# A change to a kernel

A Trainium2 kernel in raw Bass. Each change is traced through the code before it is run; then its result is given, and at the end why.

## The inputs

From the reference program:

~~~python
kernel_name = 'mk_macaron_d1_jaxref_r8_7f8258'
~~~

The reference program's inputs, by name, type and shape:

~~~text
L0_attn_x: float32 [8, 512, 128]
L0_attn_Wq: float32 [128, 1024]
L0_attn_Wk: float32 [128, 1024]
L0_attn_Wv: float32 [128, 1024]
L0_attn_Wo: float32 [1024, 128]
L0_ffn_gate_weight: float32 [32, 128]
L0_ffn_gate_bias: float32 [32]
L0_ffn_w_gate: float32 [32, 128, 64]
L0_ffn_w_up: float32 [32, 128, 64]
L0_ffn_w_down: float32 [32, 64, 128]
L0_ffn_shared_w_gate: float32 [128, 64]
L0_ffn_shared_w_up: float32 [128, 64]
L0_ffn_shared_w_down: float32 [64, 128]
L0_ffn_anchor_w_gate: float32 [16, 128, 32]
L0_ffn_anchor_w_up: float32 [16, 128, 32]
L0_ffn_anchor_w_down: float32 [16, 32, 128]
~~~

## The kernel

This version passes the check below. Parts that the changes do not touch are left out, as marked.

~~~python
from contextlib import ExitStack
import numpy as np
import concourse.bass as bass
from concourse import mybir
ALU = mybir.AluOpType
ACT = mybir.ActivationFunctionType
AX = mybir.AxisListType
F32 = mybir.dt.float32
F32R = mybir.dt.float32r
BF16 = mybir.dt.bfloat16
U32 = mybir.dt.uint32
P = 128
TB = 4
CH = TB * P
E, G, TOPK, MI = 32, 4, 6, 64
EG = E // G
L, AI = 16, 32
ROWS = 64
HT = (E * MI + L * AI + MI + P - 1) // P
H, DK = 16, 64
# ... lines 21 to 27 left out
GT = HT // CONV_GROUPS
def constants():
    ident = np.eye(P, dtype=np.float32)
    sel = np.zeros((P, HT, P), np.float32)
    for row in range(HT * P):
        if row < E * MI:
            src = row // MI
        elif row < E * MI + L * AI:
# ... lines 36 to 38 left out
        sel[src, row // P, row % P] = 1.0
        sel[ROWS + src, row // P, row % P] = 1.0
# ... lines 41 to 43 left out
    small = np.concatenate([ident, mask, iota.reshape(P, -1), tie.reshape(P, -1)], 1)
    return small.astype(np.float32), sel.reshape(P, -1)
def build(nc, x_in, wg_in, wu_in, wd_in, gate_in, bias_in, wqT_in, wkT_in, wvT_in, wo_in,
# ... lines 47 to 49 left out
    NC = T // CH
    HC = HT * P
    ctx = ExitStack()
    with ctx:
        def sb(name, shape, dt=F32):
            return ctx.enter_context(nc.sbuf_tensor(name, shape, dt))
# ... lines 56 to 58 left out
        ident = small[:, 0:P]
# ... lines 60 to 62 left out
        ident_bf, mask_bf = half[:, 0:P], half[:, P:2 * P]
        sel = sb("sel", [P, HC], F32R)
        gate_w = sb("gate_w", [P, E])
        bias = sb("bias", [P, E])
        wg = [sb(f"wg_{n}", [P, HC], F32R) for n in ("hi", "lo")]
        wu = [sb(f"wu_{n}", [P, HC], F32R) for n in ("hi", "lo")]
        wd = [sb(f"wd_{n}", [P, HC], F32R) for n in ("hi", "lo")]
# ... lines 70 to 72 left out
        mh = [sb(f"m_{n}", [P, H * P], F32R) for n in ("hi", "lo")]
        bh = sb("b_h", [P, H * P])
        x = sb("x", [P, NT, P])
        bn = sb("bn", [P, TB, 6])
        mean_var = sb("mean_var", [P, TB, 2])
        mean = sb("mean", [P, NT])
        var_eps = sb("var_eps", [P, NT])
# ... lines 80 to 90 stand in the diff
        t2 = [sb(f"t2_{i}", [P, TB * G, 2]) for i in range(4)]
        t1 = [sb(f"t1_{i}", [P, TB * G, 1]) for i in range(4)]
        gscore = sb("gscore", [P, TB * G, 1])
        gcmp = [sb(f"gcmp_{i}", [P, TB, G, G]) for i in range(3)]
# ... lines 95 to 103 left out
        wsum = sb("wsum", [P, TB, 1])
        wsum_e = sb("wsum_e", [P, TB, 1])
        wrec = sb("wrec", [P, TB, 1])
        wfac = sb("wfac", [P, TB, 1])
# ... lines 108 to 120 stand in the diff
        ffn_f = prob[:, :, :].rearrange("p a b -> p (a b)")
        silu = [ffn_f[:, i * CH:(i + 1) * CH] for i in (0, 1)]
        z = [ffn_f[:, i * CH:(i + 1) * CH] for i in (2, 3, 4)]
        NZ = 5
        pT_flat = [t[:, :, :].rearrange("p a b -> p (a b)") for t in pT]
# ... lines 126 to 132 stand in the diff
            gate_up_ps spread_ps silu_done gated_done z_done z_hi z_lo down_ps
            y_evac yT_ps x_added
            mb_ps mb_hi mb_lo zeroed
            a_xn a_xT_ps a_xT_sb a_xT_hi a_xT_lo a_xres a_xn_hi a_xn_lo
            yh_ps yh_hi yh_lo s_ps max_done exp_done rec_done norm_done
            pT_ps pT_hi pT_lo ctx_ps ctx_sb out_ps out_added stored""".split()
# ... lines 139 to 141 left out
        block = ctx.enter_context(nc.Block())
        def f32(ap):
            return ap.bitcast(F32)
        def mm3(pe, o, w, m, start, stop):
# ... lines 146 to 151 stand in the diff
            return g * HT + (j - 1 if j > 1 else -j)
        def part_slot(j):
            return j % 4 if j < HT - 1 else 4
        def part_slot_free(g, j):
            return tiles(g, j) - (HT if j == HT - 1 else 4 if j > 3 else 5)
        ROUTE = 40
        def weight_heads(k):
            k %= H // TB
            return [(k // 2) * 2 * TB + 2 * i + k % 2 for i in range(TB)]
# ... lines 161 to 166 stand in the diff
                cols = slice(k * GT * P, (k + 1) * GT * P)
                for w, src in enumerate((wg_in, wu_in, wd_in)):
                    sp.dma_start(stage[:, k % 2, w, :], src[:, cols]).then_inc(w_loads[k], 16)
            sp.dma_start(small[:, :], small_in).then_inc(s["consts_loaded"], 16)
            sp.dma_start(gate_w[:, :], gate_in).then_inc(s["consts_loaded"], 16)
            sp.dma_start(bias[:, :], bias_in.partition_broadcast(P)).then_inc(s["consts_loaded"], 16)
            for c in range(NC):
                sp.dma_start(x[:, c * TB:(c + 1) * TB, :],
                             x_in[c * CH:(c + 1) * CH, :].rearrange("(t p) d -> p t d", p=P)) \
# ... lines 176 to 185 left out
            with sp.Fori(0, NC) as c:
                sp.wait_ge(s["x_added"], (c + NC) + 1)
                sp.dma_start(out[bass.ds(c * CH, CH), :].rearrange("(t p) d -> p t d", p=P),
                             x[:, bass.ds(c * TB, TB), :]).then_inc(s["stored"], 16)
            sp.wait_ge(s["stored"], 16 * NC)
        @block.tensor
        def _(pe):
            def to_columns(dst, src, n=TB):
                for t in range(n):
                    m = pe.transpose(dst[:, t * P:(t + 1) * P], src[:, t, :], ident)
                return m
            def prep_xT(g):
# ... lines 198 to 204 stand in the diff
                m.then_inc(s["logits_ps"], 1)
            def prep_cwT(g):
                pe.wait_ge(s["route"], (g + 1) * ROUTE)
# ... lines 208 to 231 stand in the diff
                c = slice(j * P, (j + 1) * P)
                mm3(pe, psY[:, :], [w[:, c] for w in wd], [zp[0][part_slot(j)], zp[1][part_slot(j)]],
                    j == 0, j == HT - 1).then_inc(s["down_ps"], 1)
            def post_yT(g):
                pe.wait_ge(s["y_evac"], g + 1)
                to_columns(psM, yT.rearrange("p (t d) -> p t d", t=TB)).then_inc(s["yT_ps"], 1)
            def ffn_chunk(g, first, last, setup=False):
                for j in range(HT):
# ... lines 240 to 242 left out
                    if j == 2 and not last:
                        prep_xT(g + 1)
                    if j == 4 and not last:
                        prep_logits(g + 1)
                    if j == 7 and not first:
                        if not last:
                            pe.wait_ge(s["sigmoid_done"], g + 2)
                        post_yT(g - 1)
                    if j == HT - 1 and not last:
# ... lines 252 to 255 left out
                        prep_cwT(g + 1)
# ... lines 257 to 260 left out
                    elif not first:
                        down(g - 1, HT - LAG + j, False)
            def ffn(g0):
                prep_xT(g0)
                prep_logits(g0)
                pe.wait_ge(s["sigmoid_done"], g0 + 1)
                prep_cwT(g0)
                if g0 == 0:
                    pe.wait_ge(s["sel_loaded"], 16)
                ffn_chunk(g0, True, False, setup=g0 == 0)
                with pe.Fori(g0 + 1, g0 + NC - 1) as g:
                    ffn_chunk(g, False, False)
                ffn_chunk(g0 + NC - 1, False, True)
                for j in range(HT - LAG, HT):
                    down(g0 + NC - 1, j, False)
                pe.wait_ge(s["x_added"], g0 + NC - 1)
                post_yT(g0 + NC - 1)
            def a_prep(b):
                pe.wait_ge(s["a_xn"], b + 1)
                to_columns(psYh, xn).then_inc(s["a_xT_ps"], 1)
# ... lines 281 to 311 stand in the diff
                for i, (kb, q) in enumerate(blocks):
                    o = q * (q + 1) // 2 * P + kb * P
                    m = pe.transpose(psPT[part][:, i * P:(i + 1) * P], prob[:, h % 2, o:o + P], ident)
                m.then_inc(s["pT_ps"], 1)
# ... lines 316 to 331 stand in the diff
                m = mm3(pe, psC[:, q0:CH], [t[:, kb, :] for t in xnp],
                        [t[:, h % 2, o:o + w] for t in pT], kb == 0, kb == 3)
                if kb == 3:
                    m.then_inc(s["ctx_ps"], 1)
            def head_out(b, h, first):
# ... lines 337 to 340 left out
                for t in range(TB):
                    m = pe.matmul(psO[:, t * P:(t + 1) * P], ctxT[:, h % 2, t * P:(t + 1) * P],
                                  bh[:, h * P:(h + 1) * P], start=(h == 0 and t == 0),
                                  stop=(h == H - 1 and t == TB - 1), skip_group_check=True)
                m.then_inc(s["out_ps"], 1)
            def attn_slot(b, sl, first, last):
                nxt = lambda k: (b, sl + k) if sl + k < H else (b + 1, sl + k - H)
                prv = lambda k: (b, sl - k) if sl >= k else (b - 1, sl - k + H)
                have_y = not (last and sl + 2 >= H)
                have_s = not (last and sl + 1 >= H)
# ... lines 351 to 384 stand in the diff
                    if k == 0:
                        pe.wait_ge(s["gated_done"], NC * HT)
                    if k > 1:
                        pe.wait_ge(s["mb_hi"], k - 1)
                        pe.wait_ge(s["mb_lo"], min(k - 1, H // TB))
                    for i in range(TB):
                        h = weight_heads(k)[i]
                        r = slice((h % 2) * DK, (h % 2) * DK + DK)
                        a, c = (0, 1) if k < H // TB else (2, 3)
                        m = pe.matmul(psG[k % 2][:, i * P:(i + 1) * P], attn_w[r, a, h // 2, :],
                                      attn_w[r, c, h // 2, :], start=True, stop=True,
                                      skip_group_check=True)
                    m.then_inc(s["mb_ps"], 1)
                pe.wait_ge(s["x_added"], NC)
                a_prep(0)
                pe.wait_ge(s["zeroed"], 1)
                pe.wait_ge(s["cw_const"], 1)
# ... lines 402 to 409 stand in the diff
                with pe.Fori(1, NC - 1) as b:
                    for sl in range(H):
                        attn_slot(b, sl, False, False)
                for sl in range(H):
                    attn_slot(NC - 1, sl, False, True)
                for kb in range(TB):
                    head_pv(NC - 1, H - 1, kb, False)
# ... lines 417 to 423 left out
        def _(act):
            def row_std(n):
                act.wait_ge(s["stat_bn"], n * NC)
# ... lines 427 to 449 stand in the diff
                    act.wait_ge(s["down_ps"], part_slot_free(g, j))
                nc.scalar.activation(zp[0][part_slot(j)], z[j % 3], ACT.Copy).then_inc(s["z_hi"], 1)
            def y_copy(g):
                act.wait_ge(s["down_ps"], tiles(g, HT - 1))
                nc.scalar.activation(yT, psY[:, :], ACT.Copy).then_inc(s["y_evac"], 1)
            def split_group_hi(k):
                act.wait_ge(w_loads[k], 48)
                c = slice(k * GT * P, (k + 1) * GT * P)
                for w, dst in enumerate((wg, wu, wd)):
                    nc.scalar.activation(dst[0][:, c], stage[:, k % 2, w, :], ACT.Copy) \
                        .then_inc(s["wsplit_hi"], 1)
            def ffn_chunk(g, first, last, setup=False):
                for j in range(HT):
                    if j == 3 and not last:
# ... lines 464 to 466 left out
                    if j == 5 and not last:
                        prep_sigmoid(g + 1)
                    act.wait_ge(s["gate_up_ps"], tiles(g, j))
                    if not (first and j < 2):
                        act.wait_ge(s["gated_done"], two_ago(g, j))
                    nc.scalar.activation(silu[j % 2], psG[j % 2][:, :], ACT.Silu) \
                        .then_inc(s["silu_done"], 1)
                    if j > 0:
                        z_hi(g, j - 1, first and (j - 1 < 4 or j == HT))
# ... lines 476 to 516 stand in the diff
                n = b * H + h
                act.wait_ge(s["pT_ps"], n * 3 + part + 1)
                if not early:
                    act.wait_ge(s["ctx_ps"], n - 1)
                o, w = ((0, 512), (640, 512), (1152, 256))[part]
                nc.scalar.activation(pT[0][:, h % 2, o:o + w], psPT[part][:, 0:w], ACT.Copy) \
                    .then_inc(s["pT_hi"], 1)
            def ctx_copy(b, h, early):
# ... lines 525 to 528 left out
                nc.scalar.activation(ctxT[:, h % 2, :], psC[:, :], ACT.Copy).then_inc(s["ctx_sb"], 1)
            def attn_slot(b, sl, first, last):
                nxt = lambda k: (b, sl + k) if sl + k < H else (b + 1, sl + k - H)
                prv = lambda k: (b, sl - k) if sl >= k else (b - 1, sl - k + H)
                have_y = not (last and sl + 2 >= H)
                have_s = not (last and sl + 1 >= H)
# ... lines 535 to 544 stand in the diff
                pT_hi(b, sl, 1, first and sl < 2)
                if have_s:
# ... lines 547 to 558 stand in the diff
                    src = psG[k % 2][:, :].rearrange("p (j d) -> p j d", d=P)
                    if k < H // TB:
                        nc.scalar.activation(head_columns(mh[0], k), src, ACT.Copy,
                                             scale=float(DK) ** -0.5).then_inc(s["mb_hi"], 1)
                    else:
# ... lines 564 to 571 stand in the diff
                y_hi(0, 1, True)
                for sl in range(H):
                    attn_slot(0, sl, True, False)
                with act.Fori(1, NC - 1) as b:
# ... lines 576 to 589 left out
        def _(dve):
            def finish_std(n):
                k = (n - 1) * 5
                dve.wait_ge(s["stat_act"], n)
                nc.vector.reciprocal(rstd0[:, :], std[:, :]).then_inc(s["stat_dve"], 1)
                dve.wait_ge(s["stat_dve"], k + 1)
                nc.vector.tensor_tensor(newton[:, :], rstd0[:, :], rstd0[:, :], ALU.mult) \
                    .then_inc(s["stat_dve"], 1)
                dve.wait_ge(s["stat_dve"], k + 2)
                nc.vector.tensor_tensor(newton[:, :], newton[:, :], var_eps[:, :], ALU.mult) \
                    .then_inc(s["stat_dve"], 1)
                dve.wait_ge(s["stat_dve"], k + 3)
                nc.vector.tensor_scalar(newton[:, :], newton[:, :], -0.5, 1.5, ALU.mult, ALU.add) \
                    .then_inc(s["stat_dve"], 1)
                dve.wait_ge(s["stat_dve"], k + 4)
                nc.vector.tensor_tensor(rstd[:, :], rstd0[:, :], newton[:, :], ALU.mult) \
                    .then_inc(s["stat_dve"], 1)
                dve.wait_ge(s["stat_dve"], k + 5)
            def chunk_stats(c, k):
                nc.vector.tensor_copy(pace[:, :], ident[:, 0:1])
                for t in range(TB):
                    m = nc.vector.bn_stats(bn[:, t, :], x[:, bass.ds(c * TB + t, 1), :]
# ... lines 612 to 614 left out
                nc.vector.tensor_copy(pace[:, :], ident[:, 0:1])
# ... lines 616 to 619 left out
                nc.vector.tensor_copy(mean[:, bass.ds(c * TB, TB)], mean_var[:, :, 0])
                nc.vector.tensor_scalar(var_eps[:, bass.ds(c * TB, TB)], mean_var[:, :, 1],
                                        EPS, None, ALU.add).then_inc(s["stat_bn"], 1)
            def normalise(c, done):
                for t in range(TB):
                    m = nc.vector.tensor_scalar(
                        xn[:, t, :], x[:, bass.ds(c * TB + t, 1), :].rearrange("p a d -> p (a d)"),
                        mean[:, bass.ds(c * TB + t, 1)], rstd[:, bass.ds(c * TB + t, 1)],
                        ALU.subtract, ALU.mult)
                m.then_inc(s[done], 1)
            def split_group_lo(k):
                c = slice(k * GT * P, (k + 1) * GT * P)
                for w, dst in enumerate((wg, wu, wd)):
                    dve.wait_ge(s["wsplit_hi"], k * 3 + w + 1)
                    nc.vector.tensor_tensor(dst[1][:, c], stage[:, k % 2, w, :], f32(dst[0][:, c]),
                                            ALU.subtract).then_inc(s["wsplit_lo"], 1)
            def step(ins):
                ins.then_inc(s["route"], 1)
            tt = nc.vector.tensor_tensor
            def route_scores(g):
                dve.wait_ge(s["sigmoid_done"], g + 1)
                step(tt(sc[:, :, :], score[:, :, :], bias[:, :].unsqueeze(1).broadcast_to([P, TB, E]),
                        ALU.add))
                dve.wait_ge(s["route"], g * ROUTE + 1)
                v = sc[:, :, :].rearrange("p t (a b) -> p (t a) b", a=G)
                step(tt(t4[0][:, :, :], v[:, :, 0:4], v[:, :, 4:8], ALU.max))
                step(tt(t4[1][:, :, :], v[:, :, 0:4], v[:, :, 4:8], ALU.min))
            def route_top2(g):
                hi, lo = t4
                dve.wait_ge(s["route"], g * ROUTE + 3)
                step(tt(t2[0][:, :, :], hi[:, :, 0:2], hi[:, :, 2:4], ALU.max))
                step(tt(t2[1][:, :, :], hi[:, :, 0:2], hi[:, :, 2:4], ALU.min))
                step(tt(t2[2][:, :, :], lo[:, :, 0:2], lo[:, :, 2:4], ALU.max))
                dve.wait_ge(s["route"], g * ROUTE + 6)
                step(tt(t2[3][:, :, :], t2[1][:, :, :], t2[2][:, :, :], ALU.max))
            def route_group_score(g):
                hi, lo = t2[0], t2[3]
                dve.wait_ge(s["route"], g * ROUTE + 7)
                step(tt(t1[0][:, :, :], hi[:, :, 0:1], hi[:, :, 1:2], ALU.max))
                step(tt(t1[1][:, :, :], hi[:, :, 0:1], hi[:, :, 1:2], ALU.min))
                step(tt(t1[2][:, :, :], lo[:, :, 0:1], lo[:, :, 1:2], ALU.max))
                dve.wait_ge(s["route"], g * ROUTE + 10)
                step(tt(t1[3][:, :, :], t1[1][:, :, :], t1[2][:, :, :], ALU.max))
                dve.wait_ge(s["route"], g * ROUTE + 11)
                step(tt(gscore[:, :, :], t1[0][:, :, :], t1[3][:, :, :], ALU.add))
            def route_group_rank(g):
# ... lines 666 to 669 left out
                step(tt(gcmp[0][:, :, :, :], other, own, ALU.is_gt))
                step(tt(gcmp[1][:, :, :, :], other, own, ALU.is_equal))
                dve.wait_ge(s["route"], g * ROUTE + 14)
                step(tt(gcmp[2][:, :, :, :], gcmp[1][:, :, :, :], tie, ALU.mult))
                dve.wait_ge(s["route"], g * ROUTE + 15)
                step(tt(gcmp[1][:, :, :, :], gcmp[0][:, :, :, :], gcmp[2][:, :, :, :], ALU.add))
            def route_mask(g):
                dve.wait_ge(s["route"], g * ROUTE + 16)
                step(nc.vector.tensor_reduce(grank[:, :, 0], gcmp[1][:, :, :, :]
                                             .rearrange("p t a b -> p (t a) b"), AX.X, ALU.add))
                dve.wait_ge(s["route"], g * ROUTE + 17)
                step(nc.vector.tensor_scalar(gpen[:, :, :], grank[:, :, :], 1.5, NEG,
                                             ALU.is_gt, ALU.mult))
                dve.wait_ge(s["route"], g * ROUTE + 18)
                step(tt(masked[:, :, :].rearrange("p t (a b) -> p (t a) b", a=G),
                        sc[:, :, :].rearrange("p t (a b) -> p (t a) b", a=G),
                        gpen[:, :, :].broadcast_to([P, TB * G, EG]), ALU.add))
            def route_topk(g):
                dve.wait_ge(s["route"], g * ROUTE + 19)
                nc.vector.tensor_copy(pace[:, :], ident[:, 0:1])
                for t in range(TB):
                    step(nc.vector.max(top[:, t, :], masked[:, t, :]))
            def route_places(g):
                dve.wait_ge(s["route"], g * ROUTE + 23)
                nc.vector.tensor_copy(pace[:, :], ident[:, 0:1])
# ... lines 695 to 698 left out
            def route_onehot(g):
                dve.wait_ge(s["route"], g * ROUTE + 28)
                step(tt(onehot[:, :, :, :], iota.unsqueeze(1).broadcast_to([P, TB, E, TOPK]),
                        topf[:, :, 0:TOPK].unsqueeze(2).broadcast_to([P, TB, E, TOPK]),
                        ALU.is_equal))
            def route_chosen(g):
                dve.wait_ge(s["route"], g * ROUTE + 29)
                step(nc.vector.tensor_reduce(chosen[:, :, :], onehot[:, :, :, :], AX.X, ALU.add))
                step(tt(anch[:, :, :], onehot[:, :, 0:E:2, 0], onehot[:, :, 1:E:2, 0], ALU.add))
            def route_weights(g):
                dve.wait_ge(s["route"], g * ROUTE + 31)
                step(tt(wts[:, :, :], chosen[:, :, :], score[:, :, :], ALU.mult))
                step(nc.vector.tensor_scalar(cw[:, :, E:E + L], anch[:, :, :], 0.05, None, ALU.mult))
                dve.wait_ge(s["route"], g * ROUTE + 33)
                step(nc.vector.tensor_reduce(wsum[:, :, 0], wts[:, :, :], AX.X, ALU.add))
                dve.wait_ge(s["route"], g * ROUTE + 34)
                step(nc.vector.tensor_scalar(wsum_e[:, :, :], wsum[:, :, :], 1e-20, None, ALU.add))
            def route_scale(g):
                dve.wait_ge(s["route"], g * ROUTE + 35)
                step(nc.vector.reciprocal(wrec[:, :, :], wsum_e[:, :, :]))
                dve.wait_ge(s["route"], g * ROUTE + 36)
                step(nc.vector.tensor_scalar(wfac[:, :, :], wrec[:, :, :], 0.1, None, ALU.mult))
                dve.wait_ge(s["route"], g * ROUTE + 37)
                step(tt(cw[:, :, 0:E], wts[:, :, :], wfac[:, :, :].broadcast_to([P, TB, E]), ALU.mult))
            def route_parts(g, first):
# ... lines 724 to 726 left out
                step(nc.vector.tensor_copy(cw2[:, :, 0:ROWS].bitcast(F32R), cw[:, :, :]))
                dve.wait_ge(s["route"], g * ROUTE + 39)
                step(tt(cw2[:, :, ROWS:], cw[:, :, :], cw2[:, :, 0:ROWS], ALU.subtract))
# ... lines 730 to 740 stand in the diff
                dve.wait_ge(s["yT_ps"], g + 1)
                tt(xs, xs, psM[:, :].rearrange("p (t d) -> p t d", t=TB), ALU.add) \
                    .then_inc(s["x_added"], 1)
# ... lines 744 to 746 left out
            def ffn_chunk(g, g0, first, last, before):
                for j in range(HT):
                    if j == 0 and not last:
                        dve.wait_ge(s["xT_ps"], g + 1)
                        normalise(g + 1 - g0, "xn_ready")
                    dve.wait_ge(s["silu_done"], tiles(g, j))
                    if not (first and j < 3):
                        dve.wait_ge(s["z_lo"], tiles(g, j) - 3)
# ... lines 755 to 760 stand in the diff
                        route_parts(g + 1, False)
# ... lines 762 to 775 stand in the diff
                ffn_chunk(g0 + NC - 1, g0, False, True, before)
                add_y(g0 + NC - 1, before)
            def a_rows(b, first):
                if not first:
                    dve.wait_ge(s["a_xT_ps"], b)
                    dve.wait_ge(s["a_xn_lo"], b)
                normalise(b, "a_xn")
# ... lines 783 to 794 stand in the diff
                    dve.wait_ge(s["ctx_ps"], b * H)
                nc.vector.tensor_copy(xnp[0][:, :, :], xn[:, :, :]).then_inc(s["a_xn_hi"], 1)
                dve.wait_ge(s["a_xn_hi"], b + 1)
                tt(xnp[1][:, :, :], xn[:, :, :], f32(xnp[0][:, :, :]), ALU.subtract) \
                    .then_inc(s["a_xn_lo"], 1)
            def y_lo(b, h):
                n = b * H + h
                dve.wait_ge(s["yh_hi"], n + 1)
                tt(yh[1][:, h % 2, :], psYh[:, :], f32(yh[0][:, h % 2, :]), ALU.subtract) \
# ... lines 804 to 811 stand in the diff
                dve.wait_ge(s["pT_hi"], n * 3 + part + 1)
# ... lines 813 to 828 stand in the diff
                xs = x[:, bass.ds(b * TB, TB), :]
                tt(xs, xs, psO[:, :].rearrange("p (t d) -> p t d", t=TB), ALU.add) \
                    .then_inc(s["out_added"], 1)
                dve.wait_ge(s["out_added"], b + 1)
                chunk_stats(b, b + 2 * NC)
            def attn_slot(b, sl, first, last):
                nxt = lambda k: (b, sl + k) if sl + k < H else (b + 1, sl + k - H)
                have_y = not (last and sl + 2 >= H)
# ... lines 837 to 864 stand in the diff
                    nc.vector.scalar_tensor_tensor(
                        out=head_columns(mh[1], k),
                        in0=psG[k % 2][:, :].rearrange("p (j d) -> p j d", d=P),
                        scalar=float(DK) ** -0.5, in1=f32(head_columns(mh[0], k)),
                        op0=ALU.mult, op1=ALU.subtract).then_inc(s["mb_lo"], 1)
                dve.wait_ge(s["down_ps"], NC * HT)
                for t in pT:
                    m = nc.vector.memset(t[:, :, 512:640].bitcast(F32), 0.0)
# ... lines 873 to 884 stand in the diff
                with dve.Fori(1, NC - 1) as b:
                    for sl in range(H):
                        attn_slot(b, sl, False, False)
# ... lines 888 to 890 left out
            dve.wait_ge(s["consts_loaded"], 48)
# ... lines 892 to 902 left out
            attention()
            finish_std(3)
            ffn(NC, None)
# ... lines 906 to 919 stand in the diff
           L0_ffn_anchor_w_down):
    import concourse.bacc as bacc
    from concourse.bass_utils import run_bass_kernel_spmd
    x = np.asarray(L0_attn_x)
    B, S, D = x.shape
    def hidden_columns(experts, anchors, shared):
        parts = [np.asarray(w).transpose(1, 0, 2).reshape(D, -1) for w in (experts, anchors)]
        parts.append(np.asarray(shared))
        w = np.zeros((D, HT * P), np.float32)
        w[:, :sum(p.shape[1] for p in parts)] = np.concatenate(parts, 1)
        return w
    down = np.zeros((HT * P, D), np.float32)
# ... lines 932 to 935 left out
    small, sel = constants()
    arrays = {
# ... lines 938 to 940 left out
        "w_down": down.reshape(HT, P, D).transpose(1, 0, 2).reshape(P, HT * D),
# ... lines 942 to 947 left out
        "small": small, "sel": sel,
# ... lines 949 to 957 left out
~~~

## The check

Each version is built for the chip and then run in the instruction-level simulator with its race detector on. The run must end, and the outputs must be finite and agree with the reference within bounds. A version can fail by a data race, a semaphore race, a deadlock, NaN or inf, wrong values, a read of memory that it has not written, or a refusal by the build. The simulator fills memory that was never written with NaN and refuses most reads of bytes that still belong to an earlier tile. The race detector takes semaphore waits and drains, with what follows from them, as order. Queue order serves between TensorE's matmuls and transposes, except in the row-tile case below; on another engine it does not order a compute instruction's write after an earlier compute instruction's read, whatever the distance. It also counts as data races, when nothing orders them, two engines on one PSUM bank and 32-partition quadrant, reads included; two matmuls from different row tiles of one tiling mode into one bank and quadrant; and two Pool instructions in which different Q7 cores both read or both write the same 16 partitions, the cores being counted from each operand's start partition. A wait on an engine's compute instruction covers its earlier compute instructions. Most reads of SBUF or PSUM bytes last written under another tensor's name are refused, padding included.

## Change 1, to the kernel above

~~~diff
--- before.py
+++ after.py
@@ -80,11 +80,11 @@
         std = sb("std", [P, NT])
         rstd0 = sb("rstd0", [P, NT])
         newton = sb("newton", [P, NT])
+        pool_pace = sb("pool_pace", [P, 2 * TB])
         pace = sb("pace", [P, 1])
         rstd = sb("rstd", [P, NT])
         xn = sb("xn", [P, TB, P])
-        xT = sb("xT", [P, CH])
-        xTp = [sb(f"xT_{n}", [P, CH], F32R) for n in ("hi", "lo")]
+        xT_parts = [sb(f"xT_{n}", [P, 2 * CH], F32R) for n in ("hi", "lo")]
         score = sb("score", [P, TB, E])
         sc = sb("sc", [P, TB, E])
         t4 = [sb(f"t4_{i}", [P, TB * G, 4]) for i in range(2)]
@@ -108,13 +108,14 @@
         anch = sb("anch", [P, TB, L])
         cw = sb("cw", [P, TB, ROWS])
         cw2 = sb("cw2", [P, TB, 2 * ROWS])
-        cwT = sb("cwT", [P, CH], F32R)
         prob = sb("prob", [P, 2, PW])
         pT = [sb(f"pT_{n}", [P, 2, PT_W], F32R) for n in ("hi", "lo")]
         yh = [sb(f"y_{n}", [P, 2, CH], F32R) for n in ("hi", "lo")]
-        xnp = [sb(f"xn_{n}", [P, TB, P], F32R) for n in ("hi", "lo")]
+        row_parts = sb("row_parts", [P, 2, TB, P], F32R)
+        xnp = [row_parts[:, i, :, :] for i in (0, 1)]
         ctxT = sb("ctxT", [P, 2, CH])
-        yT = ctxT[:, 0, :]
+        yT, xT = ctxT[:, 0, :], ctxT[:, 1, :]
+        cwT_ring = row_parts[:, :, :, :].rearrange("p a b c -> p (a b c)")
         nmax = sb("nmax", [P, 2, TB])
         rsum = sb("rsum", [P, 2, TB])
         rrec = sb("rrec", [P, 2, TB])
@@ -126,7 +127,7 @@
         zp = [[t[:, i * CH:(i + 1) * CH] for i in range(NZ)] for t in pT_flat]
         bank = [ctx.enter_context(nc.psum_tensor(f"bank{i}", [P, 512], F32)) for i in range(8)]
         psG, psU, psW, psY, psM = bank[0:2], bank[2:4], bank[4:6], bank[6], bank[7]
-        psS, psPT, psYh, psC, psO = bank[0:2], bank[2:5], bank[5], bank[6], bank[7]
+        psS, psPT, psYh, psC, psO = bank[0:3], [bank[3], bank[4], bank[3]], bank[5], bank[6], bank[7]
         names = """consts_loaded sel_loaded attn_w_loaded
             wsplit_hi wsplit_lo stat_dve stat_act stat_rows stat_bn cw_const
             xn_ready xT_ps xT_sb logits_ps sigmoid_done route cwT_ps cwT_sb xT_hi xT_lo
@@ -146,6 +147,10 @@
             pe.matmul(o, w[0], m[0], start=start, stop=False, skip_group_check=True)
             pe.matmul(o, w[0], m[1], start=False, stop=False, skip_group_check=True)
             return pe.matmul(o, w[1], m[0], start=False, stop=stop, skip_group_check=True)
+        def of_chunk(ring, c, o=0, w=CH):
+            if isinstance(c, int):
+                return ring[:, (c % 2) * CH + o:(c % 2) * CH + o + w]
+            return ring[:, bass.ds((c % 2) * CH + o, w)]
         def tiles(g, j):
             return g * HT + j + 1
         def two_ago(g, j):
@@ -161,6 +166,9 @@
         def head_columns(t, k):
             h = weight_heads(k)[0]
             return t[:, :].rearrange("p (j two d) -> p j two d", two=2, d=P)[:, h // 2:h // 2 + TB, h % 2, :]
+        def scores_of(qb):
+            o = 2 * P if qb == 0 else 0
+            return psS[(2, 2, 1, 0)[qb]][:, o:o + (qb + 1) * P]
         @block.sync
         def _(sp):
             def load_group(sp, k):
@@ -198,7 +206,7 @@
                 pe.wait_ge(s["xn_ready"], g + 1)
                 to_columns(psM, xn).then_inc(s["xT_ps"], 1)
             def prep_logits(g):
-                pe.wait_ge(s["xT_sb"], g + 1)
+                pe.wait_ge(s["xT_hi"], g + 1)
                 for t in range(TB):
                     m = pe.matmul(psM[:, t * E:(t + 1) * E], xT[:, t * P:(t + 1) * P], gate_w[:, :],
                                   start=True, stop=True, skip_group_check=True)
@@ -208,24 +216,22 @@
                 to_columns(psM, cw2).then_inc(s["cwT_ps"], 1)
             def gate_up(g, j, first):
                 if j == 0:
-                    pe.wait_ge(s["xT_hi"], g + 1)
                     pe.wait_ge(s["xT_lo"], g + 1)
                 if not (first and j < 2):
-                    pe.wait_ge(s["silu_done"], two_ago(g, j))
                     pe.wait_ge(s["gated_done"], two_ago(g, j))
                 c = slice(j * P, (j + 1) * P)
-                mm3(pe, psG[j % 2][:, :], [w[:, c] for w in wg], [t[:, :] for t in xTp], True, True)
-                mm3(pe, psU[j % 2][:, :], [w[:, c] for w in wu], [t[:, :] for t in xTp], True, True) \
+                xp = [of_chunk(t, g) for t in xT_parts]
+                mm3(pe, psG[j % 2][:, :], [w[:, c] for w in wg], xp, True, True)
+                mm3(pe, psU[j % 2][:, :], [w[:, c] for w in wu], xp, True, True) \
                     .then_inc(s["gate_up_ps"], 1)
             def spread(g, j, first):
                 if j == 0:
                     pe.wait_ge(s["cwT_sb"], g + 1)
                 if not (first and j < 2):
                     pe.wait_ge(s["z_done"], two_ago(g, j))
-                pe.matmul(psW[j % 2][:, :], sel[:, j * P:(j + 1) * P], cwT[:, :],
+                pe.matmul(psW[j % 2][:, :], sel[:, j * P:(j + 1) * P], of_chunk(cwT_ring, g),
                           start=True, stop=True).then_inc(s["spread_ps"], 1)
             def down(g, j, first):
-                pe.wait_ge(s["z_hi"], tiles(g, j))
                 pe.wait_ge(s["z_lo"], tiles(g, j))
                 if j == 0 and not first:
                     pe.wait_ge(s["y_evac"], g)
@@ -281,31 +287,35 @@
             def head_y(b, h):
                 n = b * H + h
                 if h == 0:
-                    pe.wait_ge(s["a_xT_hi"], b + 1)
                     pe.wait_ge(s["a_xT_lo"], b + 1)
-                else:
+                if not (isinstance(b, int) and n == 0):
                     pe.wait_ge(s["yh_lo"], n)
                 c = slice(h * P, (h + 1) * P)
-                mm3(pe, psYh[:, :], [w[:, c] for w in mh], [t[:, :] for t in xTp], True, True) \
-                    .then_inc(s["yh_ps"], 1)
-            def head_scores(b, h, qb, first):
-                n = b * H + h
-                pe.wait_ge(s["yh_hi"], n + 1)
-                pe.wait_ge(s["yh_lo"], n + 1)
-                if not (first and h == 0 and qb > 1):
-                    pe.wait_ge(s["exp_done"], n * TB + (TB - 1 - qb) - 1)
-                w = max(2, qb + 1) * P
-                ps = psS[qb % 2]
-                q = slice(qb * P, (qb + 1) * P)
-                mm3(pe, ps[:, 0:w], [t[:, h % 2, q] for t in yh], [t[:, 0:w] for t in xTp], True, False)
-                pe.matmul(ps[:, q], ident_bf, mask_bf, start=False, stop=True,
-                          skip_group_check=True).then_inc(s["s_ps"], 1)
+                mm3(pe, psYh[:, :], [w[:, c] for w in mh], [of_chunk(t, b) for t in xT_parts],
+                    True, True).then_inc(s["yh_ps"], 1)
+            def head_scores(b, h, u, first):
+                n = b * H + h
+                if u == 0:
+                    pe.wait_ge(s["yh_lo"], n + 1)
+                if not (first and h == 0):
+                    pe.wait_ge(s["exp_done"], (n - 1) * TB + (1, 2, 4)[u])
+                for qb in ((3,), (2,), (1, 0))[u]:
+                    w = max(2, qb + 1) * P
+                    o = 2 * P if qb == 0 else 0
+                    q = slice(qb * P, (qb + 1) * P)
+                    mm3(pe, psS[u][:, o:o + w], [t[:, h % 2, q] for t in yh],
+                        [of_chunk(t, b, 0, w) for t in xT_parts], True, False)
+                    m = pe.matmul(psS[u][:, o + qb * P:o + (qb + 1) * P], ident_bf, mask_bf,
+                                  start=False, stop=True, skip_group_check=True)
+                m.then_inc(s["s_ps"], 1)
             def head_probT(b, h, part, first):
                 n = b * H + h
-                pe.wait_ge(s["norm_done"], n * TB + TB)
-                if not (first and h == 0):
-                    pe.wait_ge(s["pT_hi"], (n - 1) * 3 + part + 1)
-                    pe.wait_ge(s["pT_lo"], (n - 1) * 3 + part + 1)
+                if part == 0:
+                    pe.wait_ge(s["norm_done"], n * TB + TB)
+                if part == 2:
+                    pe.wait_ge(s["pT_lo"], n * 3 + 1)
+                elif not (first and h == 0):
+                    pe.wait_ge(s["pT_lo"], (n - 1) * 3 + (3 if part == 0 else 2))
                 blocks = [[(0, q) for q in range(TB)],
                           [(3, 3)] + [(1, q) for q in range(1, TB)],
                           [(2, q) for q in range(2, TB)]][part]
@@ -316,16 +326,11 @@
             def head_pv(b, h, kb, first):
                 n = b * H + h
                 if kb == 0:
-                    pe.wait_ge(s["pT_hi"], n * 3 + 1)
-                    pe.wait_ge(s["pT_lo"], n * 3 + 1)
+                    pe.wait_ge(s["pT_lo"], n * 3 + 3)
                     if h == 0:
-                        pe.wait_ge(s["a_xn_hi"], b + 1)
                         pe.wait_ge(s["a_xn_lo"], b + 1)
                     if not (first and h == 0):
                         pe.wait_ge(s["ctx_sb"], n)
-                else:
-                    pe.wait_ge(s["pT_hi"], n * 3 + (2 if kb == 1 else 3))
-                    pe.wait_ge(s["pT_lo"], n * 3 + (2 if kb == 1 else 3))
                 q0 = min(kb, TB - 2) * P
                 o = KB_OFF[kb] - (P if kb == 3 else 0)
                 w = CH - q0
@@ -351,34 +356,30 @@
                 have_v = not (first and sl < 1)
                 have_o = not (first and sl < 2)
                 if have_s:
-                    head_scores(*nxt(1), 3, False)
-                if sl == 11 and not last:
-                    pe.wait_ge(s["a_xT_sb"], b + 2)
-                if have_y and sl + 2 != H:
+                    head_scores(*nxt(1), 0, False)
+                if sl == 8 and not last:
+                    pe.wait_ge(s["yh_lo"], b * H + 10)
+                    a_prep(b + 1)
+                if sl == 9 and not last:
+                    pe.wait_ge(s["a_xT_lo"], b + 2)
+                if have_y:
                     head_y(*nxt(2))
+                head_probT(b, sl, 0, first)
                 if have_v:
                     head_pv(*prv(1), 0, first and sl < 2)
-                if sl == 10 and not last:
-                    pe.wait_ge(s["yh_lo"], b * H + 13)
-                    a_prep(b + 1)
-                head_probT(b, sl, 0, first)
-                if have_s:
-                    head_scores(*nxt(1), 2, False)
+                if have_s:
+                    head_scores(*nxt(1), 1, False)
                 head_probT(b, sl, 1, first)
                 if have_v:
                     head_pv(*prv(1), 1, first)
                 if have_s:
-                    head_scores(*nxt(1), 1, False)
+                    head_scores(*nxt(1), 2, False)
                 head_probT(b, sl, 2, first)
-                if have_s:
-                    head_scores(*nxt(1), 0, False)
                 if have_v:
                     head_pv(*prv(1), 2, first)
                     head_pv(*prv(1), 3, first)
                 if have_o:
                     head_out(*prv(2), first and sl - 2 < H)
-                if have_y and sl + 2 == H:
-                    head_y(*nxt(2))
             def attention():
                 pe.wait_ge(s["attn_w_loaded"], 64)
                 for k in range(2 * H // TB):
@@ -402,8 +403,8 @@
                 pe.wait_ge(s["mb_hi"], 2 * H // TB)
                 pe.wait_ge(s["mb_lo"], H // TB)
                 head_y(0, 0)
-                for qb in (3, 2, 1, 0):
-                    head_scores(0, 0, qb, True)
+                for u in range(3):
+                    head_scores(0, 0, u, True)
                 head_y(0, 1)
                 for sl in range(H):
                     attn_slot(0, sl, True, False)
@@ -427,23 +428,19 @@
                 nc.scalar.activation(std[:, :], var_eps[:, :], ACT.Sqrt).then_inc(s["stat_act"], 1)
             def prep_copy(g):
                 act.wait_ge(s["xT_ps"], g + 1)
-                nc.scalar.activation(xT[:, :], psM[:, :], ACT.Copy).then_inc(s["xT_sb"], 1)
+                nc.scalar.activation(xT, psM[:, :], ACT.Copy).then_inc(s["xT_sb"], 1)
+                nc.scalar.activation(of_chunk(xT_parts[0], g), psM[:, :], ACT.Copy) \
+                    .then_inc(s["xT_hi"], 1)
             def prep_sigmoid(g, first=False):
                 act.wait_ge(s["logits_ps"], g + 1)
                 if not first:
                     act.wait_ge(s["route"], g * ROUTE)
                 nc.scalar.activation(score[:, :, :].rearrange("p t e -> p (t e)"), psM[:, 0:TB * E],
                                      ACT.Sigmoid).then_inc(s["sigmoid_done"], 1)
-            def prep_parts(g, first):
-                if not first:
-                    act.wait_ge(s["gate_up_ps"], g * HT)
-                else:
-                    act.wait_ge(s["xT_sb"], g + 1)
-                nc.scalar.activation(xTp[0][:, :], xT[:, :], ACT.Copy).then_inc(s["xT_hi"], 1)
-                if not first:
-                    act.wait_ge(s["spread_ps"], g * HT)
+            def prep_cwT(g):
                 act.wait_ge(s["cwT_ps"], g + 1)
-                nc.scalar.activation(cwT[:, :], psM[:, :], ACT.Copy).then_inc(s["cwT_sb"], 1)
+                nc.scalar.activation(of_chunk(cwT_ring, g), psM[:, :], ACT.Copy) \
+                    .then_inc(s["cwT_sb"], 1)
             def z_hi(g, j, early):
                 act.wait_ge(s["z_done"], tiles(g, j))
                 if not early:
@@ -476,41 +473,35 @@
                     elif not first:
                         z_hi(g - 1, HT - 1, False)
                 if not last:
-                    prep_parts(g + 1, False)
+                    prep_cwT(g + 1)
             def ffn(g0):
                 prep_copy(g0)
                 prep_sigmoid(g0, g0 == 0)
-                prep_parts(g0, True)
+                prep_cwT(g0)
                 ffn_chunk(g0, True, False)
                 with act.Fori(g0 + 1, g0 + NC - 1) as g:
                     ffn_chunk(g, False, False)
                 ffn_chunk(g0 + NC - 1, False, True)
                 z_hi(g0 + NC - 1, HT - 1, False)
                 y_copy(g0 + NC - 1)
-            def a_copy(b):
+            def a_xT_high(b):
                 act.wait_ge(s["a_xT_ps"], b + 1)
-                nc.scalar.activation(xT[:, :], psYh[:, :], ACT.Copy).then_inc(s["a_xT_sb"], 1)
-            def a_parts(b, first):
-                if not first:
-                    act.wait_ge(s["s_ps"], b * H * TB)
-                    act.wait_ge(s["yh_ps"], b * H)
-                else:
-                    act.wait_ge(s["a_xT_sb"], b + 1)
-                nc.scalar.activation(xTp[0][:, :], xT[:, :], ACT.Copy).then_inc(s["a_xT_hi"], 1)
+                nc.scalar.activation(of_chunk(xT_parts[0], b), psYh[:, :], ACT.Copy) \
+                    .then_inc(s["a_xT_hi"], 1)
             def y_hi(b, h, early):
                 n = b * H + h
                 act.wait_ge(s["yh_ps"], n + 1)
                 if not early:
-                    act.wait_ge(s["s_ps"], (n - 1) * TB)
+                    act.wait_ge(s["s_ps"], (n - 1) * 3)
                 nc.scalar.activation(yh[0][:, h % 2, :], psYh[:, :], ACT.Copy).then_inc(s["yh_hi"], 1)
             def exp(b, h, qb, early):
                 n = b * H + h
-                act.wait_ge(s["max_done"], n * TB + TB - qb)
+                act.wait_ge(s["max_done"], n * TB + (4, 4, 2, 1)[qb])
                 if not early:
                     act.wait_ge(s["pT_ps"], (n - 1) * 3)
                 o = qb * (qb + 1) // 2 * P
                 w = (qb + 1) * P
-                nc.scalar.activation(prob[:, h % 2, o:o + w], psS[qb % 2][:, 0:w], ACT.Exp,
+                nc.scalar.activation(prob[:, h % 2, o:o + w], scores_of(qb), ACT.Exp,
                                      bias=nmax[:, h % 2, qb:qb + 1],
                                      accum_out=rsum[:, h % 2, qb:qb + 1]).then_inc(s["exp_done"], 1)
             def pT_hi(b, h, part, early):
@@ -535,10 +526,10 @@
                 early = first and sl < 1
                 if have_s:
                     exp(*nxt(1), 3, early)
-                if have_y and sl + 2 != H:
+                if sl == 8 and not last:
+                    a_xT_high(b + 1)
+                if have_y:
                     y_hi(*nxt(2), False)
-                if sl == 10 and not last:
-                    a_copy(b + 1)
                 pT_hi(b, sl, 0, first and sl < 2)
                 if have_s:
                     exp(*nxt(1), 2, early)
@@ -547,12 +538,8 @@
                     exp(*nxt(1), 1, early)
                     exp(*nxt(1), 0, early)
                 pT_hi(b, sl, 2, first and sl < 2)
-                if have_y and sl + 2 == H:
-                    a_parts(b + 1, False)
                 if not (first and sl < 1):
                     ctx_copy(*prv(1), first and sl < 3)
-                if have_y and sl + 2 == H:
-                    y_hi(*nxt(2), False)
             def attention():
                 for k in range(2 * H // TB):
                     act.wait_ge(s["mb_ps"], k + 1)
@@ -564,8 +551,7 @@
                         nc.scalar.activation(head_columns(bh, k), src, ACT.Copy) \
                             .then_inc(s["mb_hi"], 1)
                 row_std(2)
-                a_copy(0)
-                a_parts(0, True)
+                a_xT_high(0)
                 y_hi(0, 0, True)
                 for qb in (3, 2, 1, 0):
                     exp(0, 0, qb, True)
@@ -730,11 +716,10 @@
             ROUTING = {7: route_scores, 8: route_top2, 9: route_group_score, 10: route_group_rank,
                        11: route_mask, 12: route_topk, 13: route_places, 14: route_onehot,
                        15: route_chosen, 16: route_weights, 17: route_scale}
-            def xT_low(g, first=False):
-                if not first:
-                    dve.wait_ge(s["gate_up_ps"], g * HT)
+            def xT_low(g):
                 dve.wait_ge(s["xT_hi"], g + 1)
-                tt(xTp[1][:, :], xT[:, :], f32(xTp[0][:, :]), ALU.subtract).then_inc(s["xT_lo"], 1)
+                tt(of_chunk(xT_parts[1], g), xT, f32(of_chunk(xT_parts[0], g)), ALU.subtract) \
+                    .then_inc(s["xT_lo"], 1)
             def add_y(g, stats_before):
                 c = g if stats_before is not None else g - NC
                 xs = x[:, bass.ds(c * TB, TB), :]
@@ -755,6 +740,8 @@
                     tt(z[j % 3], psU[j % 2][:, :], silu[j % 2], ALU.mult).then_inc(s["gated_done"], 1)
                     if j == 9 and not first:
                         add_y(g - 1, before)
+                    if j == 5 and not last:
+                        xT_low(g + 1)
                     if j in ROUTING and not last:
                         ROUTING[j](g + 1)
                     if j == 18 and not last:
@@ -762,14 +749,12 @@
                     dve.wait_ge(s["gated_done"], tiles(g, j))
                     dve.wait_ge(s["spread_ps"], tiles(g, j))
                     tt(z[j % 3], z[j % 3], psW[j % 2][:, :], ALU.mult).then_inc(s["z_done"], 1)
-                if not last:
-                    xT_low(g + 1)
             def ffn(g0, before):
                 normalise(0, "xn_ready")
                 for k in ROUTING:
                     ROUTING[k](g0)
                 route_parts(g0, g0 == 0)
-                xT_low(g0, g0 == 0)
+                xT_low(g0)
                 ffn_chunk(g0, g0, True, False, before)
                 with dve.Fori(g0 + 1, g0 + NC - 1) as g:
                     ffn_chunk(g, g0, False, False, before)
@@ -783,12 +768,9 @@
                 dve.wait_ge(s["a_xn"], b + 1)
                 xs = x[:, bass.ds(b * TB, TB), :]
                 tt(xs, xs, xn[:, :, :], ALU.add).then_inc(s["a_xres"], 1)
-            def a_xT_low(b, first):
-                if not first:
-                    dve.wait_ge(s["yh_ps"], b * H)
-                    dve.wait_ge(s["s_ps"], b * H * TB)
+            def a_xT_low(b):
                 dve.wait_ge(s["a_xT_hi"], b + 1)
-                tt(xTp[1][:, :], xT[:, :], f32(xTp[0][:, :]), ALU.subtract) \
+                tt(of_chunk(xT_parts[1], b), psYh[:, :], f32(of_chunk(xT_parts[0], b)), ALU.subtract) \
                     .then_inc(s["a_xT_lo"], 1)
             def a_row_parts(b, first):
                 if not first:
@@ -804,8 +786,8 @@
                     .then_inc(s["yh_lo"], 1)
             def row_max(b, h, qb):
                 n = b * H + h
-                dve.wait_ge(s["s_ps"], n * TB + TB - qb)
-                nc.vector.tensor_reduce(nmax[:, h % 2, qb:qb + 1], psS[qb % 2][:, 0:(qb + 1) * P],
+                dve.wait_ge(s["s_ps"], n * 3 + (3, 3, 2, 1)[qb])
+                nc.vector.tensor_reduce(nmax[:, h % 2, qb:qb + 1], scores_of(qb),
                                         AX.X, ALU.max, negate=True).then_inc(s["max_done"], 1)
             def pT_lo(b, h, part):
                 n = b * H + h
@@ -813,16 +795,11 @@
                 o, w = ((0, 512), (640, 512), (1152, 256))[part]
                 tt(pT[1][:, h % 2, o:o + w], psPT[part][:, 0:w], f32(pT[0][:, h % 2, o:o + w]),
                    ALU.subtract).then_inc(s["pT_lo"], 1)
-            def norm(b, h):
-                n = b * H + h
-                dve.wait_ge(s["exp_done"], n * TB + TB)
-                nc.vector.reciprocal(rrec[:, h % 2, :], rsum[:, h % 2, :]).then_inc(s["rec_done"], 1)
-                dve.wait_ge(s["rec_done"], n + 1)
-                for qb in (3, 2, 1, 0):
-                    o = qb * (qb + 1) // 2 * P
-                    p = prob[:, h % 2, o:o + (qb + 1) * P]
-                    nc.vector.tensor_scalar(p, p, rrec[:, h % 2, qb:qb + 1], None, ALU.mult) \
-                        .then_inc(s["norm_done"], 1)
+            def row_rec(b, h, qb):
+                n = b * H + h
+                dve.wait_ge(s["exp_done"], n * TB + TB - qb)
+                nc.vector.reciprocal(rrec[:, h % 2, qb:qb + 1], rsum[:, h % 2, qb:qb + 1]) \
+                    .then_inc(s["rec_done"], 1)
             def add_out(b):
                 dve.wait_ge(s["out_ps"], b * H + H)
                 dve.wait_ge(s["a_xres"], b + 1)
@@ -837,28 +814,30 @@
                 have_s = not (last and sl + 1 >= H)
                 if have_s:
                     row_max(*nxt(1), 3)
-                if have_y and sl + 2 != H:
+                if sl == 8 and not last:
+                    a_xT_low(b + 1)
+                if have_y:
                     y_lo(*nxt(2))
+                if have_s:
+                    row_rec(*nxt(1), 3)
+                pT_lo(b, sl, 0)
+                if have_s:
+                    row_max(*nxt(1), 2)
+                pT_lo(b, sl, 1)
+                if have_s:
+                    row_rec(*nxt(1), 2)
+                    row_max(*nxt(1), 1)
+                    row_max(*nxt(1), 0)
                 if sl == 2 and not first:
                     add_out(b - 1)
-                if sl == 8 and not last:
+                if sl == 6 and not last:
                     a_rows(b + 1, False)
-                pT_lo(b, sl, 0)
-                if have_s:
-                    row_max(*nxt(1), 2)
-                pT_lo(b, sl, 1)
-                if have_s:
-                    row_max(*nxt(1), 1)
-                    row_max(*nxt(1), 0)
-                pT_lo(b, sl, 2)
-                if have_y and sl + 2 == H:
-                    a_xT_low(b + 1, False)
                 if sl == 0 and not first:
                     a_row_parts(b, False)
-                if have_s:
-                    norm(*nxt(1))
-                if have_y and sl + 2 == H:
-                    y_lo(*nxt(2))
+                pT_lo(b, sl, 2)
+                if have_s:
+                    row_rec(*nxt(1), 1)
+                    row_rec(*nxt(1), 0)
             def attention():
                 for k in range(H // TB):
                     dve.wait_ge(s["mb_hi"], k + 1)
@@ -873,12 +852,13 @@
                 m.then_inc(s["zeroed"], 1)
                 finish_std(2)
                 a_rows(0, True)
-                a_xT_low(0, True)
+                a_xT_low(0)
                 a_row_parts(0, True)
                 y_lo(0, 0)
                 for qb in (3, 2, 1, 0):
                     row_max(0, 0, qb)
-                norm(0, 0)
+                for qb in (3, 2, 1, 0):
+                    row_rec(0, 0, qb)
                 y_lo(0, 1)
                 for sl in range(H):
                     attn_slot(0, sl, True, False)
@@ -906,14 +886,29 @@
         @block.gpsimd
         def _(pool):
             pool.dma_start(sel[:, :], sel_in).then_inc(s["sel_loaded"], 16)
+            pool.wait_ge(s["consts_loaded"], 48)
             def z_low(g, j):
                 pool.wait_ge(s["z_hi"], tiles(g, j))
                 nc.gpsimd.tensor_tensor(zp[1][part_slot(j)], z[j % 3], f32(zp[0][part_slot(j)]),
                                         ALU.subtract).then_inc(s["z_lo"], 1)
-            for g0 in (0, NC):
-                with pool.Fori(g0, g0 + NC) as g:
-                    for j in range(HT):
-                        z_low(g, j)
+            def norm(n, par):
+                for qb in (3, 2, 1, 0):
+                    pool.wait_ge(s["rec_done"], (2 * n + par) * TB + TB - qb)
+                    k = par * TB + qb
+                    nc.gpsimd.tensor_tensor(pool_pace[:, k:k + 1], ident[:, 0:1], ident[:, 0:1], ALU.add)
+                    o = qb * (qb + 1) // 2 * P
+                    p = prob[:, par, o:o + (qb + 1) * P]
+                    nc.gpsimd.tensor_scalar(p, p, rrec[:, par, qb:qb + 1], 1.0, ALU.mult, ALU.mult) \
+                        .then_inc(s["norm_done"], 1)
+            with pool.Fori(0, NC) as g:
+                for j in range(HT):
+                    z_low(g, j)
+            with pool.Fori(0, NC * H // 2) as n:
+                norm(n, 0)
+                norm(n, 1)
+            with pool.Fori(NC, 2 * NC) as g:
+                for j in range(HT):
+                    z_low(g, j)
 def kernel(L0_attn_x, L0_attn_Wq, L0_attn_Wk, L0_attn_Wv, L0_attn_Wo, L0_ffn_gate_weight,
            L0_ffn_gate_bias, L0_ffn_w_gate, L0_ffn_w_up, L0_ffn_w_down, L0_ffn_shared_w_gate,
            L0_ffn_shared_w_up, L0_ffn_shared_w_down, L0_ffn_anchor_w_gate, L0_ffn_anchor_w_up,
~~~

### Trace

1. The hunks, in order.
- SBUF: `pool_pace` is added. `xT` and `cwT` go. `xT_parts` becomes a two-slot ring. `row_parts` backs both `xnp` and `cwT_ring`. `xT` is now `ctxT[:, 1, :]`.
- PSUM: `psS` is banks 0 to 2, `psPT` is banks 3, 4, 3, and `psYh` stays bank 5.
- Helpers: `of_chunk` and `scores_of` are new.
- PE, FFN: `prep_logits` waits on `xT_hi`. The waits on `silu_done` and `z_hi`, and the one on `xT_hi` in `gate_up`, are dropped.
- PE, attention: `head_y`, `head_scores` (three units), `head_probT` and `head_pv` get new waits. The slot is reordered, with `a_prep` at `sl == 8`.
- ACT: `prep_copy` writes two buffers, and `prep_cwT` and `a_xT_high` are new. `y_hi` and `exp` thresholds change.
- DVE: `xT_low` moves to j = 5. `a_xT_low` reads `psYh`, `row_rec` replaces `norm`, and the slot is reordered.
- Pool: waits for the constants, and runs `norm` between its two FFN loops.

2. Space per partition. `xT_parts` grows by 2 × 2048 B; `xT` and `cwT` return 2 × 2048 B. `row_parts` is 4096 B, as the two `xnp` were. The net is +32 B for `pool_pace`, too little growth for a sum.

3. Could the FFN ring be overwritten while read? Take g = 4. `prep_copy(5)` writes slot 1, last used by chunk 3. It waits `xT_ps` 6, which PE raises at j = 2 of chunk 4, after every `gate_up(3, ·)`. The skill's TensorE page states that matmuls start and complete in program order. `xT` itself was read by `prep_logits(4)` on PE and by `xT_low(4)` on DVE; `gate_up(4, 0)` waited `xT_lo` 5 first. The chain through `pe.wait_ge(s["xT_lo"], g + 1)` orders both.

4. Do the dropped FFN waits leave holes? `gated_done` comes from a DVE instruction behind `dve.wait_ge(s["silu_done"], tiles(g, j))`, and `z_lo` from Pool behind `z_hi`. Each kept wait implies the dropped one. `cwT_ring` slot (g+1)%2 was last read by `spread(g - 1, ·)`, and `prep_cwT(g + 1)` waits `cwT_ps` g+2, raised later on PE. The `xnp` writes of attention come after DVE has met all the `spread_ps` waits.

5. Score banks. Unit 0 is qb 3 in bank 0. Unit 1 is qb 2 in bank 1. Unit 2 puts qb 1 at columns 0 to 255 and qb 0 at 256 to 511 of bank 2. The second `start=True` in bank 2 clears bits of a group that is already complete and leaves its data. `scores_of(0)` reads 256:384 and `scores_of(1)` reads 0:256, which match. `s_ps` for head n reaches 3n+1, 3n+2, 3n+3, and `row_max` waits (3, 3, 2, 1)[qb]. `exp` for qb 1 and 0 waits four `max_done`, so ACT and DVE never share bank 2. Reuse waits `exp_done` 4(n−1) + (1, 2, 4)[u], which are exactly the readers of that bank.

6. Bank 3 serves parts 0 and 2. Part 2 of head n waits `pT_lo` 3n+1, and part 0 of head n+1 waits 3n+3. `pT_lo` itself waits `pT_hi`, so both readers are done. Is there a cycle? DVE reaches `pT_lo(b, sl, 0)` after `row_max(·, 3)`, `y_lo` and `row_rec(·, 3)`; those need `head_scores` unit 0, `head_y` and ACT's `exp` 3 and `y_hi`, all issued before PE blocks on part 2. None is found.

7. Pool norm. `rec_done` for head n is 4n + 4 − qb, in order 3, 2, 1, 0, and Pool waits the same value. The trip count NC·H/2 with two heads each covers NC·H heads. PE reads `prob` after `norm_done` 4n+4. `exp` of head n+2 overwrites it after `pT_ps` 3(n+1). Both Pool operands lie in SBUF. `ident` is loaded by `consts_loaded` 48. These hold.

8. `a_row_parts(b)` now stands before `pT_lo(b, 0, 2)` and waits `ctx_ps` b·H. PE raises that with `head_pv(b-1, 15, 3)` after `head_probT(b, 0, 2)`, which needs only `pT_lo(b, 0, 0)`, already issued on DVE. It can proceed.

9. Bank 5, `psYh`, has two kinds of content: y of a head, and the transpose made by `a_prep`. Take b = 0.
- Slot 7: `head_y(0, 9)` writes it, and `y_lo` brings `yh_lo` to 10.
- Slot 8 on PE: `pe.wait_ge(s["yh_lo"], b * H + 10)` passes at 10. `a_prep(b + 1)` waits `a_xn` 2 and runs `to_columns(psYh, xn)`.
- The `sl == 9` wait does not apply in slot 8.
- Still slot 8: `if have_y: head_y(*nxt(2))` is `head_y(0, 10)`, with n = 10.

10. Does anything in `head_y(0, 10)` hold it until the transpose is read? With h = 10 the `a_xT_lo` branch is skipped. The only wait is `pe.wait_ge(s["yh_lo"], n)`, that is 10, the value already met before `a_prep`. Its `mm3` writes all 512 columns of bank 5 with `start=True` straight behind the transposes.

11. The readers of the transpose are ACT in `a_xT_high(1)`, which waits `a_xT_ps` 2, and DVE in `a_xT_low(1)`, which now reads `psYh` directly after `a_xT_hi` 2. Neither result is waited for by PE before `pe.wait_ge(s["a_xT_lo"], b + 2)` in slot 9, one `head_y` too late. The old order issued `head_y` of slot 10 before `a_prep`, then waited `a_xT_sb` in slot 11 before the next `head_y`. The new order puts `a_prep` first but leaves the wait a slot later.

12. Could another edge order them? Between `a_prep(1)` and `head_y(0, 10)` PE has no other wait. ACT's `a_xT_high` is released by the last transpose's increment, at which moment the matmuls are free to run. PE writing bank 5 and ACT reading it, on the same quadrants, are unordered. The skill's PSUM page says that different engines on one bank and quadrant at once raise a collision and give bad data. DVE's read is equally exposed.

13. Weighing. The ring, score and transpose banks, and the Pool normalisation close on their waits. The fault in slot 8 occurs on the first attention chunk and has no ordering edge on any schedule. Wrong columns for chunk 1 would follow from it, but the race detector meets the unordered accesses to bank 5 first. The forecast is a data race between `head_y(0, 10)` and the reads in `a_xT_high(1)` and `a_xT_low(1)`.

Verdict before the run: it fails with a data race (chance of passing: 4 in 100).

### Result

The version failed with a data race.

~~~text
PsumBankConflict: PSUM bank conflict (core 0): Activation READ(bank5) and the earlier PE WRITE(bank5) both use PSUM bank 5, partitions 0-31, and nothing orders them: the earlier instruction is PE instruction #2217 and engine Activation is only synchronized with PE instructions through #2214.
Prior Instruction I-1604 :  PE Matmult out=[dt.float32@bank5_set:[[512, 128], [1, 512]]] in=[dt.float32r@xT_hi_set:[[1024, 128], [1, 512]], dt.float32r@m_lo_set+1280:[[2048, 128], [1, 128]]] start_tensor_calc=False stop_tensor_calc=True tile_size=(128, 128) tile_position=(0, 0)  update:S[s_yh_ps]++1
Current Instruction I-5933 : ACT Activation wait:S[s_a_xT_ps]>=2 out=[dt.float32r@xT_hi_set+512:[[1024, 128], [1, 512]]] in=[dt.float32@bank5_set:[[512, 128], [1, 512]], 0, 1, 0] func=ActivationFunctionType.Copy  update:S[s_a_xT_hi]++1
~~~

## Trying a fix

Step 10 found this. PE instruction #2217 is the last `mm3` of `head_y(0, 10)`, since `m_lo_set+1280` is head 10; `a_xT_ps` only synchronises ACT through #2214. As step 11 says, the `a_xT_lo` wait must precede that `head_y`, in slot 8.

~~~diff
--- before.py
+++ after.py
@@ -361,5 +361,5 @@
                     pe.wait_ge(s["yh_lo"], b * H + 10)
                     a_prep(b + 1)
-                if sl == 9 and not last:
+                if sl == 8 and not last:
                     pe.wait_ge(s["a_xT_lo"], b + 2)
                 if have_y:
~~~

`a_xT_lo` follows DVE's read of bank 5, and that read follows ACT's through `a_xT_hi`, so one wait covers both. A deadlock is the new risk, but ACT and DVE run `a_xT_high` and `a_xT_low` before `y_hi` and `y_lo` of head 10, and `a_xn` comes from slot 6. Later slots, the chunk turn and the second FFN went unchecked; their printed waits close, so only a hidden second fault tempers the odds. Chance of passing: 88 in 100.

The patched version passed the check.

The run confirms that the moved wait cures the fault on both readers and brings no deadlock; the version was not run on a chip. In every chunk but the last, `head_y(b, 10)` and PE's work queued behind it now wait for both reads of the transpose, an order that the shared bank requires of that `head_y`. One phrase of the try is false: "the last `mm3`". `head_y` has one `mm3`, and #2217 is its third matmul.

## Why change 1 failed

The rule is the one on the skill's PSUM page: two engines on one bank and quadrant need an order between them. Before the change, `a_prep` waited `yh_lo` b·H + 13 behind slot 10's `head_y`, and the `a_xT_sb` wait in slot 11 stood before the next one. A chip would be harmed: colliding reads return wrong data, and the transpose could be overwritten first.

The trace in hindsight. Steps 9 to 11 decided it, and they hold. The message names the ACT half of the pair; the DVE half was not reported on its own. The patched version keeps the lines behind the step 6 question about a cycle and the closings in steps 3 to 5, 7 and 8, and it passes, which agrees with them without testing each alone. No deciding step rested on left-out lines.

To carry over. When a producer that shares a PSUM bank is moved ahead of another writer on the same engine, check that an order behind the readers of its data, by a wait or a drain or by what follows from them, still stands before the very next write to that bank and quadrant, unless that write leaves its data in place or accumulates onto it and those readers wait for it too. A wait whose value was already met before the first write cannot hold the second back for the first one's readers.
